# A change to a kernel

A Trainium2 kernel in raw Bass. Each change is traced through the code before it is run; then its result is given, and at the end why.

## The inputs

From the reference program:

~~~python
kernel_name = 'mk_adj_resnorm_d4_adj_r2_2b3fbe'
~~~

The reference program's inputs, by name, type and shape:

~~~text
x: float32 [2048, 128]
adj: float32 [2048, 2048]
L0_gnn_gat_W: float32 [3, 128, 128]
L0_gnn_gat_a: float32 [3, 256, 1]
L0_gnn_edge_Wih: float32 [384, 128]
L0_gnn_edge_Whh: float32 [384, 128]
L0_gnn_edge_bih: float32 [384]
L0_gnn_edge_bhh: float32 [384]
L0_gnn_node_Wih: float32 [384, 128]
L0_gnn_node_Whh: float32 [384, 128]
L0_gnn_node_bih: float32 [384]
L0_gnn_node_bhh: float32 [384]
L1_gnn_neigh_W: float32 [128, 128]
L1_gnn_lin_W: float32 [128, 256]
L2_gnn_weight: float32 [128, 128]
L2_gnn_a_l: float32 [128]
L2_gnn_a_r: float32 [128]
L2_gnn_b: float32 [128]
L3_gnn_gcn_w: float32 [128, 128]
L3_gnn_gcn_b: float32 [128]
L3_gnn_ln_g: float32 [128]
L3_gnn_ln_b: float32 [128]
L3_gnn_w_in: float32 [128, 512]
L3_gnn_conv_w: float32 [256, 4]
L3_gnn_conv_b: float32 [256]
L3_gnn_w_xp: float32 [256, 40]
L3_gnn_w_dt: float32 [8, 256]
L3_gnn_b_dt: float32 [256]
L3_gnn_A_log: float32 [256, 16]
L3_gnn_D_skip: float32 [256]
L3_gnn_w_out: float32 [256, 128]
~~~

## The kernel

This version passes the check below. Parts that the changes do not touch are left out, as marked.

~~~python
from contextlib import ExitStack
import numpy as np
import concourse.bass as bass
from concourse import mybir
ALU = mybir.AluOpType
ACT = mybir.ActivationFunctionType
AXL = mybir.AxisListType
F32 = mybir.dt.float32
BF16 = mybir.dt.bfloat16
I32 = mybir.dt.int32
P = 128
N = 2048
NT = N // P
# ... lines 14 to 20 stand in the diff
DTR = 8
TAPS = 4
PAD = 4
HW0 = 0
EBP0 = HW0 + HEADS * N
EBM0 = EBP0 + HEADS * N
W0 = EBM0 + HEADS * N
A20 = W0 + 6 * N
B20 = A20 + 4 * N
QT0 = B20 + 4 * N // 2
BIGW = QT0 + 4 * CH + NT
ATG0 = EBP0
PM0 = ATG0 + 2 * NT * CH
X0 = NT * N
XT0 = X0 + N
A10 = XT0 + N
SC0 = XT0 + N
assert PM0 + NT * CH <= X0 and A10 + 4 * N <= BIGW and SC0 + 4 * N <= BIGW
def gnn_program(nc, t, out):
    ctx = ExitStack()
    with ctx:
        ctx.enter_context(nc.allow_non_contiguous_dma(reason="small weight vectors, laid out once"))
        def sb(name, shape, dt=F32):
            return ctx.enter_context(nc.sbuf_tensor(name, shape, dt))
        def sem(name):
            return ctx.enter_context(nc.semaphore(name))
        big = sb("big", [P, BIGW])
        PS = ctx.enter_context(nc.psum_tensor("PS", [P, 8, CH], F32))
        at_dram = nc.dram_tensor("at_dram", (N, N), F32, kind="Internal").ap()
        e_dram = nc.dram_tensor("e_dram", (6, N), F32, kind="Internal").ap()
        b_dram = nc.dram_tensor("b_dram", (NCH, STATES, CH), F32, kind="Internal").ap()
        ns = sb("ns", [P, N])
# ... lines 53 to 66 stand in the diff
        dgt = sb("dgt", [P, P])
        mk = sb("mk", [P, 1])
        flag = sb("flag", [1, 1])
        ymin = sb("ymin", [P, 6])
        zsum = sb("zsum", [P, 6])
        rz = sb("rz", [P, 6])
        stats = sb("stats", [P, NT, 6])
        mv = sb("mv", [P, NT, 2])
        rstd = sb("rstd", [P, NT])
        cst = sb("cst", [P, 2])
        bj = sb("bj", [P, NT])
        dj = sb("dj", [P, NT])
        ci = sb("ci", [P, NT])
        zi = sb("zi", [P, NT])
        neg = sb("neg", [96, 96], BF16)
        sel = sb("sel", [96, STATES, P], BF16)
        conv_b = sb("conv_b", [P, DI])
# ... lines 84 to 90 stand in the diff
        def region(at, words):
            return big[:, at:at + words]
        X = region(X0, N).rearrange("p (t f) -> p t f", f=P)
        XT = region(XT0, N)
        AT = region(0, NT * N).rearrange("p (t i) -> p t i", i=N)
        SC = region(SC0, 4 * N)
        raw = region(PM0, 19 * P).rearrange("p (b k) -> p b k", k=P)
        rawt = region(PM0 + 19 * P, 4 * P).rearrange("p (b k) -> p b k", k=P)
        upc = region(PM0 + 24 * P, 96).rearrange("p (t c) -> p t c", c=6)
        upb = region(PM0 + 25 * P, 48).bitcast(BF16).rearrange("p (t c) -> p t c", c=6)
        hw = region(HW0, HEADS * N).rearrange("p (t h f) -> p t h f", h=HEADS, f=P)
        a1 = [region(A10 + 2 * N * s, 2 * N).rearrange("p (t j) -> p t j", t=2) for s in range(2)]
# ... lines 103 to 109 stand in the diff
        bm = [region(B20 + N // 2 * k, N // 2).bitcast(BF16) for k in range(4)]
        qt = [region(QT0 + CH * k, CH) for k in range(4)]
        adj_tiles = t["adj"].rearrange("(t p) j -> p t j", p=P)
        at_tiles = at_dram.rearrange("(t p) i -> p t i", p=P)
        x_tiles = t["x"].rearrange("(t p) f -> p t f", p=P)
        x_in, gat_in, ga_in, raw_in, vec_in = sem("x_in"), sem("gat_in"), sem("ga_in"), sem("raw_in"), sem("vec_in")
        ident_ready = sem("ident_ready")
        su_mm, su_act, su_dve = sem("su_mm"), sem("su_act"), sem("su_dve")
        dch = sem("dch")
        a1_in = [sem("a1_in0"), sem("a1_in1")]
        diag_out, deg_done = sem("diag_out"), sem("deg_done")
        tr1, ev1a, ev1v = sem("tr1"), sem("ev1a"), sem("ev1v")
        masks_made, ah_done, e1_done, l1_ev = sem("masks_made"), sem("ah_done"), sem("e1_done"), sem("l1_ev")
        at_out = [sem("at_out0"), sem("at_out1")]
        comb_ready, eb_mm, eb_act, er_ready = sem("comb_ready"), sem("eb_mm"), sem("eb_act"), sem("er_ready")
        e_out, em_in, ep_in = sem("e_out"), sem("em_in"), [sem("ep_in%d" % h) for h in range(HEADS)]
        a2_in = [sem("a2_in0"), sem("a2_in1")]
        x_done, exp_done, q_done = sem("x_done"), sem("exp_done"), sem("q_done")
        tr2, qt_ready, qt_used = sem("tr2"), sem("qt_ready"), sem("qt_used")
        es_out, marked = sem("es_out"), sem("marked")
        offd_done, bm_done, rz_done, signed_step = sem("offd_done"), sem("bm_done"), sem("rz_done"), sem("signed_step")
        at_in, diag_back = [sem("at_in%d" % b) for b in range(4)], sem("diag_back")
        xt_mm, xt_ev = sem("xt_mm"), sem("xt_ev")
        gru_mm, gate, tanh_in, tanh_out, gru_out = (sem("gru_mm"), sem("gate"), sem("tanh_in"), sem("tanh_out"),
                                                    sem("gru_out"))
        st_mm = sem("st_mm")
        var_ready, std_ready, x_ready = sem("var_ready"), sem("std_ready"), sem("x_ready")
        out_sem = sem("out_sem")
        b2_in = sem("b2_in")
        l1_a, l1_add, l1_aev, l1_b = sem("l1_a"), sem("l1_add"), sem("l1_aev"), sem("l1_b")
        l1_h, l1_hev, l1_mm = sem("l1_h"), sem("l1_hev"), sem("l1_mm")
        l2_mm, l2_rb, l2_rbev, ones_col = sem("l2_mm"), sem("l2_rb"), sem("l2_rbev"), sem("ones_col")
        l2_v, l2_vec, l2_x, l2_xev = sem("l2_v"), sem("l2_vec"), sem("l2_x"), sem("l2_xev")
        gru_step = sem("gru_step")
        ones_ready, walb_ready, x_plus_b = sem("ones_ready"), sem("walb_ready"), sem("x_plus_b")
        q2_act, q2_ready, q2_used = sem("q2_act"), sem("q2_ready"), sem("q2_used")
        w2_in, w3_in, w4_in, cw_in = sem("w2_in"), sem("w3_in"), sem("w4_in"), sem("cw_in")
        sel_ready, neg_ready, xps_ready, dg_ready, wconv_ready = (sem("sel_ready"), sem("neg_ready"), sem("xps_ready"),
                                                                  sem("dg_ready"), sem("wconv_ready"))
        ones_in_dbc, na_exp, na_ready = sem("ones_in_dbc"), sem("na_exp"), sem("na_ready")
        a_mm, a_ev, g_mm, g_ev, h_ready, ht_mm, ht_ev = (sem("a_mm"), sem("a_ev"), sem("g_mm"), sem("g_ev"), sem("h_ready"),
                                                         sem("ht_mm"), sem("ht_ev"))
        conv_mm, u_ready, zp_mm, zg_ready = sem("conv_mm"), sem("u_ready"), sem("zp_mm"), sem("zg_ready")
        dbc_mm, dbc_ev, piece_ev, sub_mm = sem("dbc_mm"), sem("dbc_ev"), sem("piece_ev"), sem("sub_mm")
        dt_mm, sp_abs, sp_exp, sp_ln, dt_ready, du_ready = (sem("dt_mm"), sem("sp_abs"), sem("sp_exp"), sem("sp_ln"),
                                                            sem("dt_ready"), sem("du_ready"))
        b_out, b_in = sem("b_out"), [sem("b_in0"), sem("b_in1")]
        da_ready, dbu_ready, scan_done, state_saved = sem("da_ready"), sem("dbu_ready"), sem("scan_done"), sem("state_saved")
        c_mm, cc_ready, hcd_ready, hcp_ready = sem("c_mm"), sem("cc_ready"), sem("hcd_ready"), sem("hcp_ready")
        h_var, h_log, h_root, o_var, o_log, o_root = (sem("h_var"), sem("h_log"), sem("h_root"), sem("o_var"), sem("o_log"),
                                                      sem("o_root"))
# ... lines 161 to 165 left out
        H1, AHT = SC[:, 0:N], SC[:, N:2 * N]
        q2 = [SC[:, 0:N], SC[:, N:2 * N], SC[:, 2 * N:3 * N], XT]
        x2 = region(SC0 + 3 * N, NT * (P + 1)).rearrange("p (t f) -> p t f", f=P + 1)
# ... lines 169 to 184 left out
        hT = es
        bb = [strip(0, 0, 4), strip(0, 4, 4)]
        zg, dt_, du = [strip(0, 8, 2), strip(1, 0, 2)], [strip(0, 10, 2), strip(1, 2, 2)], [strip(0, 12, 2), strip(1, 4, 2)]
        pieces = [region(14 * N + CH // 2 * s, CH // 2).bitcast(BF16) for s in range(2)]
        dbc = region(15 * N, CH)
        xo = [strip(1, 6 + c)[:, 0, :].rearrange("p (s f) -> p s f", f=P) for c in range(NCH)]
# ... lines 191 to 194 left out
        STEPS = STATES * NCH
# ... lines 196 to 202 left out
        xtiles = X.rearrange("p t f -> p (t f)")
        def act_copy(o, i, **kw):
            return nc.scalar.activation(o, i, ACT.Copy, **kw)
        def later_loads(sp):
# ... lines 207 to 225 left out
            def store(c):
                sp.wait_ge(x_ready, 12 + c + 1 if c < NCH - 1 else 12 + NCH + 1)
                sp.dma_start(out_tiles[:, 4 * c:4 * c + 4, :], xo[c]).then_inc(out_sem, 16)
            for c in range(NCH):
# ... lines 230 to 239 left out
            store(NCH - 1)
            sp.wait_ge(out_sem, 64)
        def later_pool(pool):
            nc.gpsimd.memset(sel[:], 0.0).then_inc(sel_ready, 1)
            nc.gpsimd.memset(neg[:], 0.0).then_inc(neg_ready, 1)
            for p in range(3):
                pool.wait_ge(sel_ready, p + 1)
                nc.gpsimd.affine_select(out=sel[:], in_=sel[:], compare_op=ALU.not_equal, fill=1.0,
                                        base=-(32 * p + STATES), pattern=[[-1, STATES], [0, P]],
                                        channel_multiplier=1).then_inc(sel_ready, 1)
            pool.wait_ge(neg_ready, 1)
            nc.gpsimd.affine_select(out=neg[:, 32:96], in_=neg[:, 32:96], compare_op=ALU.not_equal, fill=-1.0, base=-32,
                                    pattern=[[-1, 64]], channel_multiplier=1).then_inc(neg_ready, 1)
# ... lines 253 to 256 left out
            nc.gpsimd.tensor_tensor(X, X, b2b.unsqueeze(1).to_broadcast([P, NT, P]), ALU.add).then_inc(x_plus_b, 1)
# ... lines 258 to 299 left out
        def later_act(act):
# ... lines 301 to 313 left out
            with act.Fori(0, NCH) as c:
# ... lines 315 to 333 left out
            def right_factor(q):
                act.wait_ge(l2_rb, q + 1)
                nc.scalar.activation(es[:, q * CH:(q + 1) * CH], PS[:, (5 + q) if q < 3 else 0, :], ACT.Exp,
                                     scale=0.8).then_inc(l2_rbev, 1)
# ... lines 338 to 347 left out
            for dst, src, sc in ((bj, 1, 1.0), (dj, 1, 0.2), (ci, 0, 0.2)):
                nc.scalar.activation(dst[:], PS[:, 4, 0:2 * NT].rearrange("p (t s) -> p t s", s=2)[:, :, src], ACT.Exp,
                                     scale=sc).then_inc(l2_vec, 1)
            act.wait_ge(l2_vec, 3)
            nc.scalar.activation(deg[:], dj[:], ACT.Copy, scale=-1.0).then_inc(l2_vec, 1)
# ... lines 353 to 355 left out
            act_copy(na, na, scale=-1.0).then_inc(na_ready, 1)
# ... lines 357 to 363 left out
            for jt in range(1, NT, 2):
# ... lines 365 to 370 left out
                nc.scalar.activation(q, es[:], ACT.Relu, scale=bj[:, jt:jt + 1], bias=deg[:, jt:jt + 1]).then_inc(q2_act, 1)
# ... lines 372 to 383 left out
            def inverse_root(ready, count, first, tiles, step, done):
# ... lines 385 to 388 left out
                nc.scalar.activation(rstd[:, cols], rstd[:, cols], ACT.Exp, scale=-0.5).then_inc(done, 1)
            def ht_copy(c, bank):
                act.wait_ge(ht_mm, c + 1)
                nc.scalar.activation(hT[:, c * CH:(c + 1) * CH], PS[:, bank, :], ACT.Identity, scale=ln_g[:],
# ... lines 393 to 422 left out
            def dt_log(c, b):
                act.wait_ge(sp_abs, 2 * c + b + 1)
                v = dt_[c % 2][:, b, :]
                nc.scalar.activation(v, v, ACT.Exp, scale=-1.0).then_inc(sp_exp, 1)
# ... lines 427 to 430 left out
            def decay(j):
# ... lines 432 to 437 left out
                nc.scalar.activation(PS[:, 5 + j % 3, :], dt_[c % 2][:, b, :], ACT.Exp,
                                     scale=na[:, b, n:n + 1]).then_inc(da_ready, 1)
# ... lines 440 to 466 left out
            def prepare(c, n):
# ... lines 468 to 493 left out
                elif n == 15 and c + 1 < NCH:
# ... lines 495 to 497 left out
            for k in range(STEPS):
# ... lines 499 to 504 left out
                if c < NCH - 1:
# ... lines 506 to 509 left out
            for half in range(2):
                inverse_root(o_var, NCH + half, 4 * (NCH - 1) + 2 * half, 2, o_log, o_root)
        def later_pe(pe):
# ... lines 513 to 516 left out
            def adjacency_product(weights, q, done):
                pe.wait_ge(diag_back, q + 1)
                for jt in range(4 * q, 4 * q + 4):
                    for c in range(NCH):
# ... lines 521 to 530 left out
            pe.wait_ge(es_out, 2 + NT // 2)
            for q in range(4):
                xt_fill(0, q, q, X)
            pe.wait_ge(xt_ev, 4)
            with pe.Fori(0, NCH) as c:
                for g in range(2):
                    pe.wait_ge(tanh_out, c * 2 + g + 1)
                    xs = (ns, es)[g][:, bass.ds(c * CH, CH)]
# ... lines 539 to 552 left out
            def x_transpose(q):
                pe.wait_ge(x_ready, q + 1)
                xt_fill(1, q, 4 + q, X)
# ... lines 556 to 578 left out
            for q in range(4):
                pe.wait_ge(x_ready, 4 + q + 1)
                xt_fill(2, q, q, X)
# ... lines 582 to 600 left out
            for jt in range(NT):
                pe.wait_ge(q2_ready, jt + 1)
                pe.wait_ge(l2_xev, jt // 4 + 1)
                for it in range(NT):
                    m = nc.tensor.matmul(sums(it, slice(0, P + 1)), q2[jt % 4][:, it * P:(it + 1) * P], x2[:, jt, :],
                                         start=(jt == 0 and it % 3 == 0), stop=(jt == NT - 1),
                                         skip_group_check=True)
# ... lines 608 to 614 left out
            def a_part(c, bank, first, last):
                for jt in range(first, last):
                    m = nc.tensor.matmul(PS[:, bank, :], X[:, jt, :], AT[:, jt, c * CH:(c + 1) * CH], start=(jt == 0),
# ... lines 618 to 648 left out
            def take_off(c, p, bank):
                pe.wait_ge(piece_ev, 3 * c + p + 1)
                nc.tensor.matmul(PS[0:96, bank, :], neg[64 * p:96, :], pieces[c % 2][64 * p:96, :], start=False, stop=True,
                                 skip_group_check=True).then_inc(sub_mm, 1)
# ... lines 653 to 718 left out
            def prepare(c, n):
# ... lines 720 to 750 left out
                if 11 <= n and c + 1 < NCH:
# ... lines 752 to 755 left out
            for k in range(STEPS):
# ... lines 757 to 760 left out
                if c < NCH - 1:
                    prepare(c + 1, n)
                if c and n == 1:
                    pe.wait_ge(yg_ready, c)
                    if c < NCH - 1:
# ... lines 766 to 768 left out
            for half in range(2):
                pe.wait_ge(yg_ready, NCH + half)
                out_product(NCH - 1, half, range(2 * half, 2 * half + 2), o_mm)
        def later_dve(dve, link):
            def norm(k, v, ready, residual):
                def scale(q):
                    dve.wait_ge(std_ready, 4 * k + q + 1)
                    link(nc.vector.reciprocal(rstd[:, 4 * q:4 * q + 4], rstd[:, 4 * q:4 * q + 4]))
# ... lines 777 to 780 left out
                for q in range(4):
                    if q == 1:
                        scale(0)
                    residual(q)
                    if q > 1:
                        scale(q - 1)
                    for i in range(4 * q, 4 * q + 4):
                        m = nc.vector.bn_stats(stats[:, i, :], v[:, i, :])
                    link(m)
# ... lines 790 to 792 left out
                scale(3)
            def add_scaled(q, bank, factors):
                for i in range(4 * q, 4 * q + 4):
                    m = nc.vector.scalar_tensor_tensor(X[:, i, :], PS[:, bank, i % 4 * P:(i % 4 + 1) * P],
                                                       factors[:, i:i + 1], X[:, i, :], ALU.mult, ALU.add)
                link(m)
# ... lines 799 to 804 left out
            link(nc.vector.scalar_tensor_tensor(rdeg[:], deg[:], 1.0, dn[:], ALU.add, ALU.add))
            link(nc.vector.reciprocal(rdeg[:], rdeg[:]))
            dve.sem_inc(gru_out, 2)
            with dve.Fori(0, NCH) as c:
# ... lines 809 to 838 left out
            norm(0, X, x_ready, after_gru)
# ... lines 840 to 851 left out
            norm(1, X, x_ready, after_layer1)
            dve.wait_ge(l2_vec, 3)
            dve.wait_ge(l2_rbev, 4)
            for jt in range(NT):
                if jt >= 4:
                    dve.wait_ge(q2_used, jt - 3)
                if jt % 2 == 0:
                    link(nc.vector.tensor_scalar(q2[jt % 4], es[:], bj[:, jt:jt + 1], dj[:, jt:jt + 1], ALU.mult, ALU.max))
                else:
                    dve.wait_ge(q2_act, jt + 1)
                nc.vector.scalar_tensor_tensor(q2[jt % 4], AT[:, jt, :], 0.0, q2[jt % 4], ALU.not_equal,
                                               ALU.mult).then_inc(q2_ready, 1)
            dve.wait_ge(x_plus_b, 1)
            def after_layer2(q):
# ... lines 866 to 869 left out
                link(m)
                link(nc.vector.tensor_scalar(zi[:, cols], zi[:, cols], 1e-12, None, ALU.max))
                link(nc.vector.reciprocal(zi[:, cols], zi[:, cols]))
                link(nc.vector.tensor_tensor(zi[:, cols], zi[:, cols], ci[:, cols], ALU.mult))
                for it in tiles:
                    m = nc.vector.scalar_tensor_tensor(X[:, it, :], sums(it, slice(0, P)), zi[:, it:it + 1], X[:, it, :],
                                                       ALU.mult, ALU.add)
                link(m)
            norm(2, X, x_ready, after_layer2)
# ... lines 879 to 887 left out
            def spread_of(v, first, count, done):
                for i in range(count):
                    m = nc.vector.bn_stats(stats[:, first + i, :], v[:, i, :])
                link(m)
# ... lines 892 to 936 left out
            def residual(c, bank, first, count, done):
                tile = 4 * c + first
                link(nc.vector.tensor_tensor(xo[c][:, first:first + count, :],
                                             PS[:, bank, first * P:(first + count) * P].rearrange("p (s f) -> p s f", f=P),
                                             X[:, tile:tile + count, :], ALU.add))
            h_spread(0)
            dve.wait_ge(h_root, 1)
            link(nc.vector.reciprocal(rstd[:, 0:4], rstd[:, 0:4]))
# ... lines 945 to 948 left out
            for k in range(STEPS):
# ... lines 950 to 954 left out
                if c < NCH - 1:
# ... lines 956 to 963 left out
                if c:
# ... lines 965 to 970 left out
                    elif n == 2:
                        dve.wait_ge(o_mm, c)
                        tile = 4 * (c - 1)
                        nc.vector.tensor_tensor(xo[c - 1], PS[:, 1, :].rearrange("p (s f) -> p s f", f=P), X[:, tile:tile + 4, :],
# ... lines 975 to 979 left out
                        rescale(xo[c - 1], 4 * (c - 1), 4, x_ready)
            last = NCH - 1
            dve.wait_ge(y_mm, STEPS)
            for half in range(2):
                gated(last, slice(half * CH // 2, (half + 1) * CH // 2), yg_ready)
            for half in range(2):
                dve.wait_ge(o_mm, last + half + 1)
                residual(last, half, 2 * half, 2, o_added)
                spread_of(xo[last][:, 2 * half:2 * half + 2, :], 4 * last + 2 * half, 2, o_var)
            for half in range(2):
                dve.wait_ge(o_root, last + half + 1)
                rescale(xo[last][:, 2 * half:2 * half + 2, :], 4 * last + 2 * half, 2, x_ready)
        @block.sync
        def _(sp):
            sp.dma_start(X, x_tiles).then_inc(x_in, 16)
            for s in range(2):
                sp.dma_start(a1[s], adj_tiles[:, 2 * s:2 * s + 2, :]).then_inc(a1_in[s], 16)
            for g in range(NCH):
                for s in range(2):
                    k = 2 * g + s
                    if k + 2 < NT // 2:
                        sp.wait_ge(tr1, 8 * (k + 1))
                        sp.wait_ge(deg_done, 2 * (k + 1))
                        sp.dma_start(a1[s], adj_tiles[:, 2 * k + 4:2 * k + 6, :]).then_inc(a1_in[s], 16)
                sp.wait_ge(ev1a, 8 * (g + 1))
                sp.wait_ge(ev1v, 8 * (g + 1))
                sp.dma_start(at_tiles[:, :, g * CH:(g + 1) * CH], atg[g % 2]).then_inc(at_out[g % 2], 16)
            sp.wait_ge(ah_done, NCH)
# ... lines 1008 to 1014 stand in the diff
                sp.wait_ge(at_out[s], 32)
            for h in range(HEADS):
                sp.dma_start(eb[:, 0, h, :], e_dram[h].partition_broadcast(P)).then_inc(ep_in[h], 16)
            sp.dma_start(aw[1], adj_tiles[:, 2:4, :]).then_inc(a2_in[1], 16)
            for h in range(HEADS):
                sp.dma_start(eb[:, 1, h, :], e_dram[HEADS + h].partition_broadcast(P)).then_inc(em_in, 16)
            with sp.Fori(0, NT // 4 - 1) as it:
                for s in range(2):
                    sp.wait_ge(q_done, it * 6 + 3 * (s + 1))
                    sp.dma_start(aw[s], adj_tiles[:, bass.ds(it * 4 + 4 + 2 * s, 2), :]).then_inc(a2_in[s], 16)
            sp.wait_ge(q_done, 3 * (NT // 2 - 1))
            sp.dma_start(X, x_tiles).then_inc(x_in, 16)
            sp.wait_ge(em_in, 16 * HEADS)
            sp.wait_ge(qt_used, 4 + 4 * 48)
            sp.wait_ge(q_done, 3 * NT // 2)
            for s in range(2):
                sp.wait_ge(at_out[s], 32)
            for b in range(NT // 4):
                sp.dma_start(AT[:, 4 * b:4 * b + 4, :], at_tiles[:, 4 * b:4 * b + 4, :]).then_inc(at_in[b], 16)
            later_loads(sp)
        @block.gpsimd
        def _(pool):
            nc.gpsimd.memset(ident[:], 0.0).then_inc(ident_ready, 1)
# ... lines 1038 to 1053 stand in the diff
            act.dma_start(raw[:, 16:19, :], t["L0_gnn_gat_W"].rearrange("h k f -> k h f")).then_inc(gat_in, 16)
            act.dma_start(raw[:, 15, :], t["L2_gnn_weight"]).then_inc(gat_in, 16)
            for h in range(HEADS):
                act.dma_start(ga[:, h, :], t["L0_gnn_gat_a"][h].rearrange("(s f) o -> f (s o)", f=P)).then_inc(ga_in, 16)
            act.dma_start(a2[:, 0:1], t["L2_gnn_a_l"].rearrange("(f o) -> f o", o=1)).then_inc(ga_in, 16)
            act.dma_start(a2[:, 1:2], t["L2_gnn_a_r"].rearrange("(f o) -> f o", o=1)).then_inc(ga_in, 16)
            gru = ["edge_Wih", "edge_Whh", "node_Wih", "node_Whh"]
            for k, name in enumerate(gru):
                act.dma_start(raw[:, 3 * k:3 * k + 3, :],
                              t["L0_gnn_" + name].rearrange("(g p) k -> p g k", p=P)).then_inc(raw_in, 16)
            act.dma_start(raw[:, 12, :], t["L1_gnn_neigh_W"]).then_inc(raw_in, 16)
            act.dma_start(raw[:, 13:15, :], t["L1_gnn_lin_W"].rearrange("o (b c) -> o b c", c=P)).then_inc(raw_in, 16)
            for k, name in enumerate(["edge_bih", "edge_bhh", "node_bih", "node_bhh"]):
                act.dma_start(gb[:, k, :], t["L0_gnn_" + name].rearrange("(g p) -> p g", p=P)).then_inc(vec_in, 16)
            act.wait_ge(su_mm, 1)
            nc.scalar.activation(rawt[:], PS[:, 0, :].rearrange("p (b k) -> p b k", k=P), ACT.Copy).then_inc(su_act, 1)
            act.wait_ge(su_mm, 6)
            nc.scalar.activation(wa[:], PS[:, 5, 0:6], ACT.Copy).then_inc(su_act, 1)
            nc.scalar.activation(war[:], PS[:, 5, 6:8], ACT.Copy).then_inc(su_act, 1)
            for g in range(NCH):
                for k in range(4):
                    tile = 4 * g + k
                    act.wait_ge(diag_out, tile + 1)
                    if tile:
                        act.wait_ge(deg_done, tile)
                    if tile == 4:
                        act.wait_ge(su_mm, 23)
                    nc.scalar.activation(XT if g else es[:], a1[tile // 2 % 2][:, tile % 2, :], ACT.Copy,
                                         accum_out=deg[:, tile:tile + 1]).then_inc(deg_done, 1)
                    for b in range(2):
                        act.wait_ge(tr1, 4 * tile + b + 1)
                        if k == 0 and b == 0 and g >= 2:
                            act.wait_ge(at_out[g % 2], 16)
                            act.wait_ge(ah_done, g - 1)
                            act.wait_ge(masks_made, 4 * (g - 1))
                        nc.scalar.activation(atg[g % 2][:, 4 * b:4 * b + 4, k * P:(k + 1) * P],
                                             PS[:, b, :].rearrange("p (t i) -> p t i", i=P),
                                             ACT.Copy).then_inc(ev1a, 1)
                    if g == 0:
                        for jt in range(4 * k, 4 * k + 2):
                            act.wait_ge(su_mm, 7 + jt)
                            nc.scalar.activation(hw[:, jt].rearrange("p h f -> p (h f)"), PS[:, 4 + jt % 4, 0:HEADS * P],
                                                 ACT.Copy).then_inc(su_act, 1)
                if g == 0:
                    for q in range(4):
                        n = 4 if q < 3 else 3
                        act.wait_ge(su_mm, 24 + q)
                        nc.scalar.activation(wt[:, 4 * q:4 * q + n, :],
                                             PS[:, 5 + q % 3, 0:n * P].rearrange("p (b k) -> p b k", k=P),
# ... lines 1103 to 1109 stand in the diff
                for j in tiles:
                    s = 2 * (k % 3) + j
                    act.wait_ge(x_done, it * 12 + 2 * k + j + 1)
                    e = nc.scalar.activation(w[s], w[s], ACT.Exp, bias=ymin[:, s:s + 1], scale=-1.0,
                                             accum_out=zsum[:, s:s + 1])
                    if j == 1:
                        e.then_inc(exp_done, 1)
            def evacuate(it, k, parts):
                for v in parts:
                    act.wait_ge(tr2, it * 48 + 8 * k + v + 25)
                    act.wait_ge(qt_used, it * 48 + 8 * k + v + 1)
                    nc.scalar.activation(qt[v % 4], PS[:, v % 4, :], ACT.Copy).then_inc(qt_ready, 1)
            def support(it, pair):
                act.wait_ge(qt_used, it * 48 + 24 * pair + 28)
                act.wait_ge(er_ready, 4)
                nc.scalar.activation(es[:, bass.ds(it * CH + 256 * pair, 256)], PS[:, 4 + pair, 0:256], ACT.Copy,
                                     scale=1.0 / HEADS).then_inc(es_out, 1)
            def four_tiles(it, last):
                for k in range(6):
                    ahead = k < 4 or not last
                    evacuate(it, k, range(0, 3))
                    if k == 3:
                        support(it, 0)
                    if ahead:
                        softmax(it, k + 2, [0])
                    evacuate(it, k, range(3, 6))
                    if ahead:
                        softmax(it, k + 2, [1])
# ... lines 1138 to 1146 left out
        def _(pe):
            pe.wait_ge(ident_ready, 6)
# ... lines 1149 to 1153 left out
            for q in range(4):
                for b in range(4):
                    m = transpose_into(1 + q, b * P, X[:, 4 * q + b, :])
# ... lines 1157 to 1159 left out
            for h in range(HEADS):
                nc.tensor.matmul(PS[:, 5, 2 * h:2 * h + 2], rawt[:, 1 + h, :], ga[:, h, :], start=True, stop=True)
            nc.tensor.matmul(PS[:, 5, 6:8], rawt[:, 0, :], a2[:], start=True, stop=True).then_inc(su_mm, 1)
            def head_features(k):
                for jt in range(4 * k, 4 * k + 4):
# ... lines 1165 to 1169 left out
                    nc.tensor.matmul(PS[:, 4 + b, 0:HEADS * P], XT[:, jt * P:(jt + 1) * P],
                                     raw[:, 16:19, :].rearrange("p h f -> p (h f)"), start=True,
                                     stop=True).then_inc(su_mm, 1)
            def rest_of_setup():
                pe.wait_ge(su_act, 3 + 7)
                for jt in range(NT):
                    m = nc.tensor.matmul(PS[:, 4, 6 * jt:6 * jt + 6], XT[:, jt * P:(jt + 1) * P], wa[:], start=True,
                                         stop=True)
                m.then_inc(su_mm, 1)
                pe.wait_ge(raw_in, 16 * 6)
                pe.wait_ge(su_act, 3 + 8)
                pe.wait_ge(su_dve, 4 + 8)
                for q in range(4):
                    if q == 3:
                        pe.wait_ge(su_act, 3 + 8 + 1)
                    for b in range(4 if q < 3 else 3):
                        m = transpose_into(5 + q % 3, b * P, raw[:, 4 * q + b, :])
                    m.then_inc(su_mm, 1)
            def products(g, q):
                pe.wait_ge(ev1a, 8 * (g + 1))
                pe.wait_ge(ev1v, 8 * (g + 1))
                if q == 0 and g >= 2:
                    pe.wait_ge(l1_ev, 2 * (g - 1))
                if q == 0 and g == 0:
                    pe.wait_ge(su_act, 15)
                    pe.wait_ge(su_dve, 13)
                for jt in range(4 * q, 4 * q + 4):
                    m = nc.tensor.matmul(PS[:, 4 + g % 2, :], X[:, jt, :], atg[g % 2][:, jt, :],
                                         start=(jt == 0), stop=(jt == NT - 1))
# ... lines 1199 to 1208 stand in the diff
            for g in range(NCH):
                for k in range(4):
                    tile = 4 * g + k
                    pe.wait_ge(diag_out, tile + 1)
                    for b in range(4):
                        if tile:
                            pe.wait_ge(ev1a if b < 2 else ev1v, 2 * (tile - 1) + b % 2 + 1)
                        for c in range(4):
                            m = transpose_into(b, c * P, a1[tile // 2 % 2][:, tile % 2, (4 * b + c) * P:(4 * b + c + 1) * P])
                        m.then_inc(tr1, 1)
                    if g == 0:
                        head_features(k)
                    else:
                        products(g - 1, k)
                if g == 0:
# ... lines 1224 to 1234 stand in the diff
            with pe.Fori(0, NT // 4) as it:
                for k in range(6):
                    h = k % 3
                    pe.wait_ge(q_done, it * 6 + k + 1)
                    def fill(v):
                        pe.wait_ge(qt_ready, it * 48 + 8 * k + v + 1)
                        for c in range(2):
                            for j in range(2):
                                m = transpose_into(v % 4, 256 * c + j * P, w[2 * (k % 3) + j][:, (2 * v + c) * P:(2 * v + c + 1) * P])
                        m.then_inc(tr2, 1)
                    def multiply(v):
                        pe.wait_ge(qt_ready, it * 48 + 8 * k + v + 5)
                        if h == 0 and v == 0:
                            pe.wait_ge(es_out, it * 2 + k // 3 + 1)
                        for c in range(2):
                            jt = 2 * v + c
                            m = nc.tensor.matmul(PS[:, 4 + k // 3, 0:256], hw[:, jt, h, :], qt[v % 4][:, 256 * c:256 * c + 256],
                                                 start=(h == 0 and jt == 0), stop=(h == 2 and jt == NT - 1))
                        m.then_inc(qt_used, 1)
                    fill(0)
                    fill(1)
                    for v in range(8):
                        if v + 2 < 8:
                            fill(v + 2)
                        multiply(v)
            later_pe(pe)
        @block.vector
        def _(dve):
            count = [0]
            def link(ins):
                count[0] += 1
                ins.then_inc(dch, 1)
                dve.wait_ge(dch, count[0])
# ... lines 1268 to 1270 left out
            nc.vector.memset(mk[:], 0.0).then_inc(marked, 1)
            def stationary_pieces():
                dve.wait_ge(su_mm, 23)
                link(nc.vector.tensor_copy(upc[:], PS[:, 4, 0:96].rearrange("p (t c) -> p t c", c=6)))
                dve.wait_ge(ident_ready, 6)
                for p in range(3):
                    link(nc.vector.tensor_copy(upb[:], upc[:]))
                    for s in range(2):
                        part = upb[:].rearrange("p t (h s) -> p t h s", s=2)[:, :, :, s]
                        nc.vector.tensor_copy(smask[:, 0, :, 1 + 9 * s + 3 * p:4 + 9 * s + 3 * p], part)
                        last = nc.vector.tensor_copy(smask[:, 1, :, 10 - 9 * s + 3 * p:13 - 9 * s + 3 * p], part)
                    if p < 2:
                        link(last)
                        link(nc.vector.tensor_tensor(upc[:], upc[:], upb[:], ALU.subtract))
                last.then_inc(su_dve, 1)
                dve.wait_ge(vec_in, 16 * 4)
                for g in range(2):
                    nc.vector.tensor_tensor(gbs[:, g, :], gb[:, 2 * g, 0:2], gb[:, 2 * g + 1, 0:2], ALU.add)
            def masks(g, q):
                if q == 0:
                    if g == 0:
                        dve.wait_ge(su_mm, 27)
                        dve.wait_ge(su_dve, 13)
                    dve.wait_ge(ev1a, 8 * (g + 1))
                    dve.wait_ge(ev1v, 8 * (g + 1))
                    if g:
                        dve.wait_ge(e1_done, g)
                src = atg[g % 2][:, 4 * q:4 * q + 4, :]
                nc.vector.tensor_scalar(pm[0][:, 4 * q:4 * q + 4, :], src, 0.0, None, ALU.is_gt)
                nc.vector.tensor_scalar(pm[1][:, 4 * q:4 * q + 4, :], src, 0.0, None, ALU.is_lt).then_inc(masks_made, 1)
            def rows_out(g):
                dve.wait_ge(ah_done, g + 1)
# ... lines 1303 to 1309 stand in the diff
                    blk = a1[tile // 2 % 2][:, tile % 2, tile * P:(tile + 1) * P]
                    dve.wait_ge(a1_in[tile // 2 % 2], 16 * (tile // 4 + 1))
                    if tile:
                        dve.wait_ge(diag_out, tile)
                    link(nc.vector.tensor_tensor(dgt[:], blk, ident[:], ALU.mult))
                    nc.vector.reduce_sum(dn[:, tile:tile + 1], dgt[:], AXL.X)
                    nc.vector.tensor_tensor(blk, blk, dgt[:], ALU.subtract).then_inc(diag_out, 1)
                    if g >= 1:
                        masks(g - 1, k)
                    for b in range(2, 4):
                        dve.wait_ge(tr1, 4 * tile + b + 1)
                        if k == 0 and b == 2 and g >= 2:
                            dve.wait_ge(at_out[g % 2], 16)
                            dve.wait_ge(ah_done, g - 1)
                        nc.vector.tensor_copy(atg[g % 2][:, 4 * b:4 * b + 4, k * P:(k + 1) * P],
                                              PS[:, b, :].rearrange("p (t i) -> p t i", i=P)).then_inc(ev1v, 1)
                    if g == 0:
                        for jt in range(4 * k + 2, 4 * k + 4):
                            dve.wait_ge(su_mm, 7 + jt)
                            nc.vector.tensor_copy(hw[:, jt].rearrange("p h f -> p (h f)"),
                                                  PS[:, 4 + jt % 4, 0:HEADS * P]).then_inc(su_dve, 1)
                if g == 0:
                    stationary_pieces()
                if g >= 1:
                    rows_out(g - 1)
            for k in range(4):
                masks(NCH - 1, k)
            rows_out(NCH - 1)
# ... lines 1338 to 1347 stand in the diff
                def chain(it, ins):
                    steps[0] += 1
                    ins.then_inc(signed_step, 1)
                    dve.wait_ge(signed_step, it * 84 + steps[0])
                def edge_mask(it, k, j):
                    pair = k // 3 % 2
                    tile = it * 4 + 2 * (k // 3) + j
                    if j == 0:
                        dve.wait_ge(a2_in[pair], it * 16 + 16 * (k // 6) + 16)
                    blk = aw[pair][:, j, bass.ds(tile * P, P)]
                    nc.vector.tensor_tensor(blk, blk, dgt[:], ALU.mult).then_inc(offd_done, 1)
                    dve.wait_ge(offd_done, tile + 1)
                    nc.vector.tensor_scalar(bm[2 * pair + j], aw[pair][:, j, :], 0.0, MASKED, ALU.is_le,
                                            ALU.mult).then_inc(bm_done, 1)
                    dve.wait_ge(bm_done, tile + 1)
                def logits(it, k, j):
                    pair, h = k // 3 % 2, k % 3
                    s = 2 * h + j
                    if h == 0 and k:
                        edge_mask(it, k, j)
                    dve.wait_ge(ep_in[h], 16)
                    if signed:
                        dve.wait_ge(em_in, 16 * HEADS)
                    dve.wait_ge(tr2, it * 48 + 8 * k + 8)
                    dve.wait_ge(marked, it * 12 + 2 * k + j + 1)
                    nc.vector.memset(mk[:], 0.0).then_inc(marked, 1)
                    if not signed:
                        m = nc.vector.tensor_tensor_reduce(
                            out=w[s], in0=bm[2 * pair + j], in1=eb[:, 0, h, :], scale=1.0, scalar=3.0e38,
                            op0=ALU.add, op1=ALU.min, accum_out=ymin[:, s:s + 1])
                    else:
                        a = aw[pair][:, j, :]
                        chain(it, nc.vector.tensor_tensor(w[s], bm[2 * pair + j], eb[:, 0, h, :], ALU.add))
                        for half in range(2):
                            cols = slice(half * N // 2, (half + 1) * N // 2)
                            spare = PS[:, 6:8, :].rearrange("p b c -> p (b c)")
                            chain(it, nc.vector.tensor_scalar(spare, a[:, cols], 0.0, MASKED, ALU.is_ge, ALU.mult))
                            chain(it, nc.vector.tensor_tensor(spare, spare, eb[:, 1, h, cols], ALU.add))
                            chain(it, nc.vector.tensor_tensor(w[s][:, cols], spare, w[s][:, cols], ALU.min))
                        m = nc.vector.tensor_reduce(ymin[:, s:s + 1], w[s], AXL.X, ALU.min)
# ... lines 1388 to 1412 left out
            link(nc.vector.tensor_scalar(dgt[:], ident[:], -1.0, 1.0, ALU.mult, ALU.add))
# ... lines 1414 to 1417 left out
            later_dve(dve, link)
# ... lines 1419 to 1423 left out
def kernel(**inputs):
# ... lines 1425 to 1434 left out
    out = nc.dram_tensor("out_x", (N, P), F32, kind="ExternalOutput").ap()
# ... lines 1436 to 1438 left out
~~~

## The check

Each version is built for the chip and then run in the instruction-level simulator with its race detector on. The run must end, and the outputs must be finite and agree with the reference within bounds. A version can fail by a data race, a semaphore race, a deadlock, NaN or inf, wrong values, a read of memory that it has not written, or a refusal by the build. The simulator fills memory that was never written with NaN and refuses most reads of bytes that still belong to an earlier tile.

## Change 1, to the kernel above

~~~diff
--- before.py
+++ after.py
@@ -14,7 +14,7 @@
 CH = 512
 NCH = N // CH
 HEADS = 3
-ROWS = 1 + 2 * 3 * HEADS
+SLOT = 20
 MASKED = 9.0e15
 DI = 2
 STATES = 16
@@ -53,14 +53,15 @@
         es = sb("es", [P, N])
         wt = sb("wt", [P, 15, P])
         ident = sb("ident", [P, P])
-        smask = sb("smask", [P, 2, NT, 20], BF16)
+        stripes = sb("stripes", [P, 2 * NT * SLOT + 32 - SLOT], BF16)
+        smask = stripes[:, 0:2 * NT * SLOT].rearrange("p (s t c) -> p s t c", s=2, c=SLOT)
         wa = sb("wa", [P, 6])
         ga = sb("ga", [P, HEADS, 2])
         war = sb("war", [P, 2])
         a2 = sb("a2", [P, 2])
         gb = sb("gb", [P, 4, 3])
         gbs = sb("gbs", [P, 2, 2])
-        comb = sb("comb", [P, 2, HEADS])
+        comb = sb("comb", [P, 1 + 2 * HEADS])
         dn = sb("dn", [P, NT])
         deg = sb("deg", [P, NT])
         rdeg = sb("rdeg", [P, NT])
@@ -84,7 +85,7 @@
         dskip = sb("dskip", [P, DI])
         ln_g = sb("ln_g", [P, 1])
         ln_b = sb("ln_b", [P, 1])
-        spare = smask[:].rearrange("p s t c -> p (s t c)").bitcast(F32)
+        spare = stripes[:, 0:2 * NT * SLOT].bitcast(F32)
         na = spare[:, 0:DI * STATES].rearrange("p (b n) -> p b n", b=DI)
         w_xp = spare[:, 2 * DI * STATES:2 * DI * STATES + DI * 40].rearrange("p (b k) -> p b k", b=DI)
         state = spare[:, DI * STATES:2 * DI * STATES].rearrange("p (n b) -> p n b", b=DI)
@@ -103,7 +104,7 @@
         atg = [region(ATG0 + NT * CH * g, NT * CH).rearrange("p (t i) -> p t i", i=CH) for g in range(2)]
         pm = [region(PM0 + NT * CH // 2 * m, NT * CH // 2).bitcast(BF16).rearrange("p (t i) -> p t i", i=CH)
               for m in range(2)]
-        e_rows = region(XT0, N)[0:6]
+        e_rows = region(XT0, N)[0:7]
         eb = region(EBP0, 6 * N).rearrange("p (s h j) -> p s h j", s=2, h=HEADS)
         w = [region(W0 + N * k, N) for k in range(6)]
         aw = [region(A20 + 2 * N * s, 2 * N).rearrange("p (t j) -> p t j", t=2) for s in range(2)]
@@ -1008,7 +1009,7 @@
             sp.wait_ge(deg_done, NT)
             sp.dma_start(aw[0], adj_tiles[:, 0:2, :]).then_inc(a2_in[0], 16)
             sp.wait_ge(er_ready, 4)
-            sp.dma_start(e_dram, e_rows).then_inc(e_out, 16)
+            sp.dma_start(e_dram, e_rows[1:7]).then_inc(e_out, 16)
             sp.wait_ge(e_out, 16)
             sp.wait_ge(e1_done, NCH)
             for s in range(2):
@@ -1038,16 +1039,21 @@
             nc.gpsimd.memset(cst[:, 0:1], 1e-5).then_inc(ident_ready, 1)
             nc.gpsimd.memset(cst[:, 1:2], 1.0).then_inc(ident_ready, 1)
             nc.gpsimd.memset(smask[:, 0], 0.0).then_inc(ident_ready, 1)
-            nc.gpsimd.memset(smask[:, 1], 1.0).then_inc(ident_ready, 1)
+            nc.gpsimd.memset(stripes[:, NT * SLOT:], 1.0).then_inc(ident_ready, 1)
             pool.wait_ge(ident_ready, 5)
             nc.gpsimd.affine_select(out=ident[:], in_=ident[:], compare_op=ALU.not_equal, fill=1.0, base=0,
                                     pattern=[[-1, P]], channel_multiplier=1).then_inc(ident_ready, 1)
-            nc.gpsimd.memset(comb[0:ROWS], 0.0).then_inc(comb_ready, 1)
-            for p in range(3):
-                pool.wait_ge(comb_ready, p + 1)
-                nc.gpsimd.affine_select(out=comb[0:ROWS], in_=comb[0:ROWS], compare_op=ALU.not_equal, fill=-1.0,
-                                        base=-(1 + 3 * p), pattern=[[-9, 2], [-1, 3]],
-                                        channel_multiplier=1).then_inc(comb_ready, 1)
+            nc.gpsimd.memset(comb[:], 0.0).then_inc(comb_ready, 1)
+            for g in range(4):
+                pool.wait_ge(comb_ready, 4 * g + 1)
+                nc.gpsimd.affine_select(out=comb[:, 0:1], in_=comb[:, 0:1], compare_op=ALU.not_equal, fill=1.0,
+                                        base=-32 * g, pattern=[[0, 1]], channel_multiplier=1).then_inc(comb_ready, 1)
+                for p in range(3):
+                    pool.wait_ge(comb_ready, 4 * g + p + 2)
+                    rows = comb[:, 1:7].rearrange("p (s h) -> p s h", s=2)
+                    nc.gpsimd.affine_select(out=rows, in_=rows, compare_op=ALU.not_equal, fill=-1.0,
+                                            base=-(32 * g + 1 + 3 * p), pattern=[[-9, 2], [-1, 3]],
+                                            channel_multiplier=1).then_inc(comb_ready, 1)
             later_pool(pool)
         @block.scalar
         def _(act):
@@ -1103,7 +1109,7 @@
                                              ACT.Copy).then_inc(su_act, 1)
             for q in range(NCH):
                 act.wait_ge(eb_mm, q + 1)
-                nc.scalar.activation(qt[q][0:6], PS[0:6, q, :], ACT.Copy, scale=0.2).then_inc(eb_act, 1)
+                nc.scalar.activation(qt[q][0:7], PS[0:7, q, :], ACT.Copy, scale=0.2).then_inc(eb_act, 1)
             act.sem_inc(qt_ready, 4)
             act.sem_inc(es_out, 2)
             def softmax(it, k, tiles):
@@ -1199,10 +1205,12 @@
                 if q == 3:
                     m.then_inc(ah_done, 1)
                 pe.wait_ge(masks_made, 4 * g + q + 1)
-                for jt in range(4 * q, 4 * q + 4):
-                    for s in range(2):
-                        m = nc.tensor.matmul(PS[0:ROWS, 6 + g % 2, :], smask[:, s, jt, 0:ROWS], pm[s][:, jt, :],
-                                             start=(jt == 0 and s == 0), stop=(jt == NT - 1 and s == 1))
+                for s in range(2):
+                    for c in range(4):
+                        at = (s * NT + 4 * q + c) * SLOT
+                        m = nc.tensor.matmul(PS[32 * c:32 * (c + 1), 6 + g % 2, :], stripes[:, at:at + 32], pm[s][:, 4 * q + c, :],
+                                             start=(q == 0 and s == 0), stop=(q == 3 and s == 1), skip_group_check=True,
+                                             tile_position=(0, 32 * c))
                 if q == 3:
                     m.then_inc(e1_done, 1)
             pe.wait_ge(su_dve, 4)
@@ -1224,11 +1232,10 @@
                     rest_of_setup()
             for k in range(4):
                 products(NCH - 1, k)
-            pe.wait_ge(comb_ready, 4)
+            pe.wait_ge(comb_ready, 17)
             for q in range(NCH):
                 pe.wait_ge(l1_ev, 2 * (q + 1))
-                nc.tensor.matmul(PS[0:6, q, :], comb[0:ROWS].rearrange("p s h -> p (s h)"),
-                                 es[0:ROWS, q * CH:(q + 1) * CH], start=True, stop=True).then_inc(eb_mm, 1)
+                nc.tensor.matmul(PS[0:7, q, :], comb[:], es[:, q * CH:(q + 1) * CH], start=True, stop=True).then_inc(eb_mm, 1)
             pe.wait_ge(er_ready, 4)
             pe.sem_inc(tr2, 24)
             pe.sem_inc(qt_used, 4)
@@ -1303,7 +1310,7 @@
                 nc.vector.tensor_copy(ns[:, g * CH:(g + 1) * CH], PS[:, 4 + g % 2, :]).then_inc(l1_ev, 1)
                 dve.wait_ge(e1_done, g + 1)
                 dve.wait_ge(deg_done, 4)
-                nc.vector.tensor_copy(es[0:ROWS, g * CH:(g + 1) * CH], PS[0:ROWS, 6 + g % 2, :]).then_inc(l1_ev, 1)
+                nc.vector.tensor_copy(es[:, g * CH:(g + 1) * CH], PS[:, 6 + g % 2, :]).then_inc(l1_ev, 1)
             for g in range(NCH):
                 for k in range(4):
                     tile = 4 * g + k
@@ -1338,10 +1345,10 @@
             dve.wait_ge(deg_done, NT)
             for q in range(NCH):
                 dve.wait_ge(eb_act, q + 1)
-                nc.vector.tensor_tensor(e_rows[:, q * CH:(q + 1) * CH], PS[0:6, q, :], qt[q][0:6],
+                nc.vector.tensor_tensor(e_rows[:, q * CH:(q + 1) * CH], PS[0:7, q, :], qt[q][0:7],
                                         ALU.min).then_inc(er_ready, 1)
-            dve.wait_ge(l1_ev, 2 * NCH)
-            link(nc.vector.tensor_reduce(flag[:], es[0:1, :], AXL.X, ALU.max))
+            dve.wait_ge(er_ready, 4)
+            link(nc.vector.tensor_reduce(flag[:], e_rows[0:1, :], AXL.X, ALU.max))
             negative = dve.value_load(flag[:].bitcast(I32), min_val=0, max_val=0x7fffffff)
             def attention(signed):
                 steps = [0]
~~~

### Trace

1. Hunks in order.
- `ROWS` becomes `SLOT = 20`.
- `stripes` is [P, 652] bf16, with `smask` a view of its first 640 columns. `comb` becomes [P, 7].
- `spare` now views `stripes[:, 0:640]`.
- `e_rows` has 7 partitions of `region(XT0, N)`.
- SP sends `e_rows[1:7]` to `e_dram`.
- The Pool memset covers the tail of `stripes`, and `comb` is built with 17 increments of `comb_ready`.
- The ACT copy uses `qt[q][0:7]`, `PS[0:7, q, :]`.
- PE: four column tiles into bank 6 + g % 2; `comb` matmul with K = 128; wait for 17.
- DVE: `es` is evacuated on all partitions.
- DVE: the min runs over 7 rows, and the flag is reduced from `e_rows[0:1]` after `er_ready` 4.

2. Width of `stripes`. 2*16*20 + 12 = 652. The last slice starts at (16 + 15)*20 = 620 and ends at 652, in bounds. `memset(smask[:, 0], 0.0)` covers 0..319 and `memset(stripes[:, NT * SLOT:], 1.0)` covers 320..651, so the tail is written. `ident_ready` still gets five memset increments and then the sixth. DVE waits for 6 before its writes to `smask`, and PE waits for `su_dve` 13 before the first product. The growth is 24 bytes per partition, and a row of 1304 bytes is a multiple of 4. Closed.

3. Is `comb` counted right? The memset gives 1. For g = 0 the waits are 1, 2, 3, 4 and the count ends at 5. For g = 1 they are 5, 6, 7, 8, and for g = 3 they are 13 to 16, ending at 17. PE waits `comb_ready, 17`. Contents: column 0 gets 1.0 at partitions 0, 32, 64, 96. Column 1 + 3s + h gets -1 at 32g + 1 + 3p + 9s + h. The columns of `smask[:, 0]` are `1 + 9 * s + 3 * p` plus h, the same numbers. Closed.

4. Column tiles. For g = 0, q = 0, s = 0, c = 0..3 the outputs are partitions 0-31, 32-63, 64-95, 96-127, each with `start=True`. The Trainium skill (PSUM) says `first_mm` clears bits per bank and quadrant written, so the four groups do not clear each other. In quadrant c the sum runs over q = 0..3 and s = 0, 1: eight matmuls, covering jt = 4q + c once per s. The 32 weight columns start at partition 0 with K = 128, and the tile position (0, 32c) matches the output's start partition. All four are one row tile, so the different-row-tile collision does not apply. The last matmul, c = 3 and s = 1, carries `e1_done`; PE matmuls complete in program order, so one increment covers all four. Closed.

5. Do the extra rows poison anything? Rows 20..31 of each quadrant come from the next slot's first twelve columns, which are finite. `comb` is 0 at rows 19..31, so they contribute zero. All 128 rows of `es` are now read by the `comb` matmul, and DVE writes all 128 from the fully written bank. ACT's scratch writes of `es` for tiles 0..3 are covered by `dve.wait_ge(deg_done, 4)`; tiles from g = 1 write `XT`. Closed.

6. Bank reuse. For g = 2, q = 0 PE waits `l1_ev` 2*(2-1) = 2, which is both evacuations of g = 0, so bank 6 is free. At g = 3 it waits for 4, covering bank 7. Closed.

7. Value of the flag. Row 0 of the matmul is the count n of negative entries per column summed over four quadrants. The min of n and 0.2n is 0.2n, which is zero only for n = 0. Could it be -0, making the int32 bits negative? The products at partitions 0, 32, 64, 96 are +0 and a sum with +0 stays +0. The test of the flag bits therefore keeps its meaning. Compute operands `e_rows[0:7]`, `PS[0:7]`, `qt[q][0:7]` all start at partition 0, and the DMA source at partition 1 is ordinary for a DMA. Closed.

8. The moved read: `link(nc.vector.tensor_reduce(flag[:], e_rows[0:1, :], AXL.X, ALU.max))`. Who writes those bytes before, and who after? The writer before is the DVE min, and `dve.wait_ge(er_ready, 4)` orders it. For the bytes afterwards the layout is needed:
- HW0 = 0, EBP0 = 3N, EBM0 = 6N, W0 = 9N, A20 = 15N.
- X0 = 16N, XT0 = 17N.
- `aw[1]` is region(A20 + 2N, 2N) = 17N..19N, and `e_rows` is 17N..18N.
So `aw[1]` covers `e_rows` completely, on all 128 partitions, partition 0 included.

9. When is `aw[1]` loaded? SP runs: wait `er_ready` 4; DMA of `e_rows[1:7]`; wait `e_out` 16; wait `e1_done` NCH; wait `at_out[s]` 32; three `eb` DMAs into 3N.. (nothing waits on them); then `sp.dma_start(aw[1], adj_tiles[:, 2:4, :])`. The waits `e1_done` and `at_out` are increments from PE and from SP's own DMAs, all possible before the flag reduce. `e_out` says only that the DMA finished reading rows 1..6. The last signal from DVE in this chain is the fourth `er_ready`, which comes from the min before the reduce. The reduce increments only `dch`, through `link`, and no printed line of this SP stretch waits on `dch`.

10. Was the old read protected? It read `es[0:1, :]`, outside `big`, so the load of `aw[1]` could not touch it. The old wait on `e_out` protected `e_rows` since its only late reader was that DMA. The new second reader has no such guard. Timing does not order it either: the reduce over 2048 fp32 elements at 1x takes over 2 µs, in the range of one small DMA round trip, and anyway no semaphore links them.

11. Other overlaps. The `aw[0]` DMA writes 15N..17N, which does not reach 17N. `eb` spans 3N..9N. ACT's scratch copies into `XT` precede `deg_done` NT, which DVE waits for before the min. Support writes to `es` by ACT wait for `er_ready` 4, which follows the `comb` matmuls. Nothing else new is unordered.

12. Weighing. Counts, column tiles, accumulation flags and the flag's value hold. The one fault is a write-after-read hazard on partition 0 of 17N..18N between the DVE flag reduce and SP's load of `aw[1]`. It is unordered on every schedule, so the race detector should report it before any output is compared. The forecast is a data race.

Verdict before the run: it fails with a data race (chance of passing: 5 in 100).

### Result

The version failed with a data race.

~~~text
RaceCondition: Single-core race (core 0)
WRITE(big) without proper synchronization with prior op READ(big) which is DVE instruction #158, but this WRITE is only synchronized with DVE instructions through #157. The current op is SDMA packets on HWDGE queue of SP (qSPDynamicHW) engines 0,1,2,3,4,5,6,7,8,9,10,11,12,13,14,15 (#17 on engine 0).
Prior Instruction I-4754 : DVE TensorReduce wait:S[er_ready]>=4 out=[dt.float32@flag_set:[[1, 1], [1, 1]]] in=[dt.float32@big_set+34816:[[45072, 1], [1, 2048]]] op=AluOpType.max axis=AxisListType.X  update:S[dch]++1
Current Instruction I-97 :  SP DMACopy out=[dt.float32@big_set+34816:[[45072, 128], [2048, 2], [1, 2048]]] in=[dt.float32@in_adj_set+524288:[[2048, 128], [262144, 2], [1, 2048]]] queue=qSPDynamicHW mode=Copy oob_is_err=True cce_op=AluOpType.bypass single_packet=False ant_dge_precooked=True  update:S[a2_in1]+=16
~~~

## Trying a fix

Steps 8 to 10 of the trace already found this fault. The unsynchronized READ, DVE #158, is I-4754, the flag reduce of `e_rows[0:1]` at `big` offset 34816 = 17N; the WRITE, I-97, is SP's `aw[1]` load. SP needs a completion count from that reduce, placed just before that load.

~~~diff
--- before.py
+++ after.py
@@ -1017,4 +1017,5 @@
             for h in range(HEADS):
                 sp.dma_start(eb[:, 0, h, :], e_dram[h].partition_broadcast(P)).then_inc(ep_in[h], 16)
+            sp.wait_ge(er_ready, 5)
             sp.dma_start(aw[1], adj_tiles[:, 2:4, :]).then_inc(a2_in[1], 16)
             for h in range(HEADS):
@@ -1349,5 +1350,6 @@
                                         ALU.min).then_inc(er_ready, 1)
             dve.wait_ge(er_ready, 4)
-            link(nc.vector.tensor_reduce(flag[:], e_rows[0:1, :], AXL.X, ALU.max))
+            nc.vector.tensor_reduce(flag[:], e_rows[0:1, :], AXL.X, ALU.max).then_inc(er_ready, 1)
+            dve.wait_ge(er_ready, 5)
             negative = dve.value_load(flag[:].bitcast(I32), min_val=0, max_val=0x7fffffff)
             def attention(signed):
~~~

The reduce raises `er_ready` to 5 on completion, and both `value_load` and the `aw[1]` load wait for it. The printed waits for 4 stay safe: the fifth increment follows the four counted ones, since the reduce waits for them. `link` counts its own calls, so dropping one keeps `dch` consistent on printed lines. Before the reduce DVE needs nothing that the later load supplies, so no cycle forms. What remains is a fault hidden behind this race. Chance of passing: 88 in 100.

The patched version passed the check.

The run confirms that the order from the flag reduce to the `aw[1]` load satisfies the check; the patched version was not run on a chip. The patch cures the fault and keeps the whole change. It gives up the possible overlap of the flag reduce with the `aw[1]` load, and SP's later DMAs, the second three `eb` loads first, queue behind the same wait.

## Why change 1 failed

The message gives the rule that decides the case: a write must be synchronized with the prior read of the same bytes, and a count from that read's producer does not supply this.

In the passing kernel the reduce read `es[0:1, :]`, which is outside `big`. The late reader of `e_rows` was the DMA, and `e_out` covered it.

A chip is exposed too: the Trainium skill's architecture overview calls unsynced concurrent access to the same memory a real hazard. Adjacency bytes in partition 0 could corrupt the flag.

The trace in hindsight. The forecast was right, by the real cause. Step 8 decided it by placing `aw[1]` over `e_rows`, and step 9 showed that no SP wait follows the reduce.

One aside in step 9 is false: of the three `eb` DMAs it says "nothing waits on them", but DVE has `dve.wait_ge(ep_in[h], 16)` in `logits`. SP itself does not wait on them before the load, and DVE's wait does not hold SP, so the finding stands. The same step says that `e_out` "says only that the DMA finished reading rows 1..6"; its full count also says that the rows have landed in `e_dram`, but it still says nothing about the reduce.

The pass of the patched version, which keeps the column tiles, the 32-wide slices and the new `comb`, supports steps 2 to 7 in the simulator; it settles nothing about the chip.

To carry over. When a read moves to a buffer that shares a region with a later DMA destination, check that the DMA's issuer waits for that reader's completion, directly or through a signal ordered after it, and not merely on the producer's semaphore that both of them share.
